# A change to a kernel

A Trainium2 kernel in Tile for eight cores. Each change is traced through the code before it is run; then its result is given, and at the end why.

## The inputs

From the reference program:

~~~python
kernel_name = 'mk_sandwich_d2_jaxref_r8_17ba9d'
~~~

The reference program's inputs, by name, type and shape, before any split over the cores:

~~~text
L0_attn_x: bfloat16 [8, 512, 128]
L0_attn_Wq: bfloat16 [128, 128]
L0_attn_Wk: bfloat16 [128, 128]
L0_attn_Wv: bfloat16 [128, 128]
L0_attn_Wu: bfloat16 [128, 128]
L0_attn_bu: bfloat16 [128]
L0_ffn_router_ln_scale: bfloat16 [128]
L0_ffn_router_ln_bias: bfloat16 [128]
L0_ffn_router_w: bfloat16 [8, 128]
L0_ffn_router_b: bfloat16 [8]
L0_ffn_expert_ln_scale: bfloat16 [8, 128]
L0_ffn_expert_ln_bias: bfloat16 [8, 128]
L0_ffn_w1: bfloat16 [8, 512, 128]
L0_ffn_b1: bfloat16 [8, 512]
L0_ffn_w2: bfloat16 [8, 128, 512]
L0_ffn_b2: bfloat16 [8, 128]
L1_attn_W_q: bfloat16 [128, 128]
L1_attn_W_k: bfloat16 [32, 128]
L1_attn_W_v: bfloat16 [32, 128]
L1_attn_W_o: bfloat16 [128, 128]
L1_ffn_W_r: bfloat16 [128, 128]
L1_ffn_W_k: bfloat16 [128, 128]
L1_ffn_W_v: bfloat16 [128, 128]
L1_ffn_mu_r: bfloat16 [128]
L1_ffn_mu_k: bfloat16 [128]
~~~

## The kernel

This version passes the check below. Parts that the changes do not touch are left out, as marked.

~~~python
from contextlib import ExitStack
import numpy as np
from concourse import mybir
F32 = mybir.dt.float32
BF = mybir.dt.bfloat16
FP = mybir.dt.float16
I32 = mybir.dt.int32
ALU = mybir.AluOpType
ACT = mybir.ActivationFunctionType
AX = mybir.AxisListType
GROUP = [list(range(8))]
NWARM = 26
LIMIT0 = 9.5
LIMIT1 = 60.0
SCALE0 = float(128.0 ** -0.5)
SCALE1 = float(8.0 ** -0.5)
def input_shard_spec():
    return {"L0_attn_x": (("core_a", "core_b", "hbm"), None, None)}
def _table():
    j = np.arange(64, dtype=np.float32)
    theta = (1.0 / np.power(np.float32(10000.0), j / np.float32(64))).astype(np.float32)
    ang = np.arange(512, dtype=np.float32)[:, None] * theta[None, :]
    c, sn = np.cos(ang), np.sin(ang)
    cc = np.concatenate([c, c], 1).reshape(4, 128, 128).transpose(1, 0, 2).reshape(128, 512)
    ss = np.concatenate([-sn, sn], 1).reshape(4, 128, 128).transpose(1, 0, 2).reshape(128, 512)
    iota = np.tile(np.arange(8, dtype=np.float32), (128, 2))
    return np.concatenate([cc, ss, iota], 1).astype(np.float16)
READY = dict(x0=2100, x1=2500, wk=2000, wq=2300, wv=2500, vec=6000, wun=4000, rbp=7000, eyeb=1500, headf=2200, w1T=11000, w2T=15000, b2p=15500, l1w=18500, tab=19500)
LATENCY = {
    ("P", "D"): 200, ("P", "A"): 200, ("P", "P"): 0, ("P", "G"): 200,
    ("D", "P"): 150, ("D", "D"): 130, ("D", "G"): 160, ("D", "A"): 150,
    ("A", "P"): 175, ("A", "D"): 220, ("A", "A"): 0, ("A", "G"): 200, ("A", "S"): 150,
    ("G", "D"): 75, ("G", "P"): 150, ("G", "G"): 100, ("G", "A"): 150,
    ("D", "S"): 150, ("G", "S"): 150, ("S", "S"): 0, ("S", "D"): 0, ("S", "P"): 0, ("S", "G"): 0,
}
class VT:
    def __init__(self, kind):
        self.kind, self.base = kind, None
    def ap(self, shape, dt):
        a = self.base
        if dt != a.dtype:
            a = a.bitcast(dt)
        a = a[0:shape[0], 0:int(np.prod(shape[1:]))]
        if len(shape) == 3:
            return a.rearrange("p (a b) -> p a b", b=shape[2])
        if len(shape) == 4:
            return a.rearrange("p (a b c) -> p a b c", b=shape[2], c=shape[3])
        return a
class Op:
    def __init__(self, eng, dur, fn, r, w, lag, table):
        self.eng, self.dur, self.fn, self.lag, self.table = eng, dur, fn, lag, table
        self.vts = [k for k in list(r) + list(w) if isinstance(k, VT)]
        self.preds, self.succs = {}, []
        self.start = None
# ... lines 55 to 73 left out
def list_schedule(ops, slots, t0):
# ... lines 75 to 77 left out
    last = {}
# ... lines 79 to 82 left out
    engine = {}
# ... lines 84 to 87 left out
    while ready:
# ... lines 89 to 113 left out
        engine[op.eng] = t + op.dur
# ... lines 115 to 124 left out
        for sx in op.succs:
            waiting[sx] -= 1
            if not waiting[sx]:
                ready.append(sx)
    assert len(order) == len(ops)
    return sorted(order, key=lambda o: o.start)
class K:
    def __init__(self, tc, ins, outs):
        self.tc, self.nc, self.ins, self.out = tc, tc.nc, ins, outs[0]
    def consts(self):
        nc, per = self.nc, self.per
        g = nc.gpsimd
        def t(shape, dt, name, val=None, eng=None):
            r = per.tile(shape, dt, name=name)
            if val is not None:
                (eng or g).memset(r[:], val)
            return r
        self.eyeb = t([128, 128], BF, "eyeb", 1.0)
        g.affine_select(out=self.eyeb[:], in_=self.eyeb[:], pattern=[[-1, 128]], base=0, channel_multiplier=1, compare_op=ALU.is_equal, fill=0.0)
        self.mhalf = t([128, 4], F32, "mhalf", -0.5)
        self.ebase = t([128, 2], F32, "ebase", float(np.e))
        self.eps = t([128, 24, 2, 6], F32, "eps", 0.0, nc.vector)
        nc.vector.memset(self.eps[:, :, 1, 2:3], 128.0 * 1e-5)
        self.eps4 = t([128, 4, 2, 6], F32, "eps4", 0.0, nc.vector)
        nc.vector.memset(self.eps4[:, :, 1, 2:3], 128.0 * 4e-5)
        self.headf = t([128, 16], F32, "headf", 1.0)
        g.affine_select(out=self.headf[:], in_=self.headf[:], pattern=[[-8, 16]], base=0, channel_multiplier=1, compare_op=ALU.is_ge, fill=0.0)
        g.affine_select(out=self.headf[:], in_=self.headf[:], pattern=[[8, 16]], base=7, channel_multiplier=-1, compare_op=ALU.is_ge, fill=0.0)
        self.va0 = t([128, 4, 16, 9], FP, "va0", 1.0, nc.vector)
        self.b1p = per.tile([128, 8, 512], BF, name="b1p")
    def consts2(self):
        nc, per = self.nc, self.per
        g = nc.gpsimd
        def t(shape, dt, name, val, key):
            r = per.tile(shape, dt, name=name)
            self.op("G", 100 + int(0.9 * np.prod(shape[1:])) // (2 if dt != F32 else 1), lambda: g.memset(r[:], val), [], [key])
            return r
        self.eyem = per.tile([128, 128], BF, name="eyem")
        self.op("G", 230, lambda: g.tensor_copy(self.eyem[:], self.eyeb[:]), ["eyeb"], ["eyem"])
        self.op("G", 135, lambda: g.memset(self.eyem[0:1, :], -1.0), ["eyem"], ["eyem"])
        self.row0 = t([128, 128], BF, "row0", 0.0, "row0")
        self.op("G", 135, lambda: g.memset(self.row0[0:1, :], 1.0), ["row0"], ["row0"])
        self.xh = per.tile([128, 4, 128], FP, name="xh")
        self.op("G", 60, lambda: g.memset(self.xh[:, :, 0:1], 1.0), [], ["xh1"])
        self.gb = t([128, 4, 128], BF, "gb", 0.0, "gbz")
        self.op("G", 3700, lambda: g.memset(self.b1p[:], 0.0), [], ["b1z"])
        self.op("S", 50, lambda: nc.sync.dma_start(out=self.b1p[0:1, :, :], in_=self.ins["L0_ffn_b1"][None, :, :]), ["b1z", "tab"], ["b1p"], lag=2500)
        self.headb = per.tile([128, 16], BF, name="headb")
        self.op("G", 136, lambda: g.tensor_copy(self.headb[:], self.headf[:]), ["headf"], ["headb"])
# ... lines 174 to 177 left out
    def load_weights(self):
        nc, ins, per = self.nc, self.ins, self.per
        self.x = per.tile([128, 4, 128], BF, name="x")
        xs = ins["L0_attn_x"][0, :, :].rearrange("(i p) f -> p i f", p=128)
        self.wn = {}
        def nat(key, rows, eng):
            t = per.tile([rows, 128], BF, name="n_" + key)
            eng.dma_start(out=t[:], in_=ins[key][:, :])
            self.wn[key] = t
# ... lines 187 to 191 left out
        self.wz = per.tile([128, 512], BF, name="wz")
# ... lines 193 to 196 left out
        self.bup = per.tile([128, 128], BF, name="bup")
        nc.vector.memset(self.bup[:], 0.0)
        self.rbp = per.tile([128, 8], BF, name="rbp")
        nc.vector.memset(self.rbp[:], 0.0)
        self.b2p = per.tile([128, 128], BF, name="b2p")
        nc.vector.memset(self.b2p[:], 0.0)
        self.vec = per.tile([28, 128], BF, name="vec")
# ... lines 204 to 212 left out
        self.w1T = per.tile([128, 4096], BF, name="w1T")
        self.w2T = per.tile([128, 4, 1024], BF, name="w2T")
# ... lines 215 to 224 left out
        self.tab = per.tile([128, 1040], FP, name="tab")
        nc.sync.dma_start(out=self.tab[:], in_=nc.inline_tensor(arr, name="rope_tab")[:])
        self.cc = self.tab[:, 0:512].rearrange("p (i f) -> p i f", i=4)
        self.ss = self.tab[:, 512:1024].rearrange("p (i f) -> p i f", i=4)
        self.iota = self.tab[:, 1024:1040].rearrange("p (j e) -> p j e", j=2)
    def buf(self, name, shape, dt):
        if name not in self.bufs:
            self.bufs[name] = self.per.tile(shape, dt, name="b_" + name)
        return self.bufs[name]
    def setup(self):
        ps = self.psum
        pairs = [ps.tile([128, 1024], F32, name="pair%d" % n) for n in range(2)]
        singles = [ps.tile([128, 512], F32, name="single%d" % n) for n in range(4)]
        self.bufs, self.rec = {}, None
        self.pool = {
            "S": [p[:] for p in pairs],
            "B": [p[:] for p in singles],
            "P": [self.per.tile([128, 1024], FP, name="P%d" % n)[:] for n in range(8)],
# ... lines 243 to 256 left out
        self.gates = b("gates", [128, 4, 8], F32)
# ... lines 258 to 261 left out
    def vt(self, kind):
        v = VT(kind if kind != "O" else "B")
        if self.rec is None:
            if kind == "O":
                v.base = self.pool["B"][3]
            else:
                n = self.ring[kind] = self.ring.get(kind, -1) + 1
                v.base = self.pool[kind][n % (3 if kind == "B" else len(self.pool[kind]))]
        return v
    def op(self, eng, dur, fn, r=(), w=(), lag=0, table=None):
        if self.rec is None:
            fn()
        else:
            self.rec.append((Op(eng, dur, fn, r, w, lag, table), list(r), list(w)))
    def tw(self, dst, key, wkey, rkey):
        nc = self.nc
        w = self.wn[key]
        r = w.shape[0]
        v = self.vt("B")
        self.op("P", 60, lambda: nc.tensor.transpose(v.ap([128, r], BF), w[:], self.eyeb[0:r, 0:r]), [rkey], [v])
        self.op("D", 131, lambda: nc.vector.tensor_copy(dst, v.ap([128, r], BF)), [v], [wkey])
    def prep_a(self):
        nc, per = self.nc, self.per
        vec, mm = nc.vector, nc.tensor.matmul
        self.wu = wu = per.tile([128, 128], BF, name="wu")
        self.vT = vT = per.tile([128, 28], BF, name="vT")
        self.A = A = per.tile([128, 9, 128], BF, name="A")
        wr = per.tile([128, 8], F32, name="wr")
        self.wr2 = wr2 = per.tile([128, 2, 8], FP, name="wr2")
        self.w1 = w1 = per.tile([128, 8, 512], FP, name="w1")
        v = self.vt("B")
        self.op("P", 60, lambda: nc.tensor.transpose(v.ap([128, 28], BF), self.vec[:], self.eyeb[0:28, 0:28]), ["vec"], [v])
        self.op("D", 80, lambda: vec.tensor_copy(vT[:], v.ap([128, 28], BF)), [v], ["vT"])
        self.tw(wu[:], "L0_attn_Wu", "wu", "wun")
        self.op("D", 700, lambda: vec.tensor_tensor(out=A[:], in0=self.eyem[:].unsqueeze(1).to_broadcast([128, 9, 128]), in1=vT[:, 0:9].unsqueeze(2).to_broadcast([128, 9, 128]), op=ALU.mult), ["vT", "eyem"], ["A"])
        self.op("D", 80, lambda: vec.tensor_copy(A[:, :, 0], vT[:, 9:18]), ["vT"], ["A"])
        p = self.vt("B")
        self.op("P", 60, lambda: mm(p.ap([128, 8], F32), lhsT=A[:, 8, :], rhs=vT[:, 20:28], start=True, stop=True), ["A", "vT"], [p])
        self.op("D", 80, lambda: vec.tensor_tensor(out=wr[:], in0=p.ap([128, 8], F32), in1=self.rbp[:], op=ALU.add), [p, "rbp"], ["wr"])
        self.op("D", 80, lambda: vec.tensor_copy(wr2[:, 0, :], wr[:]), ["wr"], ["wr2"])
        self.op("D", 80, lambda: vec.tensor_tensor(out=wr2[:, 1, :], in0=wr[:], in1=wr2[:, 0, :], op=ALU.subtract), ["wr", "wr2"], ["wr2"])
        for e in range(8):
            self.prep_w1(e)
    def prep_w1(self, e):
        nc = self.nc
        v = self.vt("B")
        self.op("P", 230, lambda: nc.tensor.matmul(v.ap([128, 512], F32), lhsT=self.A[:, e, :], rhs=self.w1T[:, 512 * e:512 * e + 512], start=True, stop=True), ["A", "w1T"], [v])
        self.op("D", 602, lambda: nc.vector.tensor_tensor(out=self.w1[:, e, :], in0=v.ap([128, 512], F32), in1=self.b1p[:, e, :], op=ALU.add), [v, "b1p"], ["w1_%d" % (e // 2)])
    def prep_b(self):
        nc, per = self.nc, self.per
        vec = nc.vector
        self.wq1 = wq1 = per.tile([128, 192], BF, name="wq1")
        self.wk1 = wk1 = per.tile([128, 4, 4, 8], BF, name="wk1")
        self.wf = wf = per.tile([128, 512], BF, name="wf")
        mu = per.tile([128, 4], F32, name="mu")
        self.wmix = wmix = per.tile([128, 4, 128], FP, name="wmix")
        self.tw(wq1[:, 128:160], "L1_attn_W_k", "wq1k", "l1w")
        self.tw(wq1[:, 160:192], "L1_attn_W_v", "wq1v", "l1w")
        self.tw(wq1[:, 0:128], "L1_attn_W_q", "wq1q", "l1w")
        self.op("D", 110, lambda: vec.tensor_copy(wk1[:], wq1[:, 128:160].rearrange("k (g d) -> k g d", g=4).unsqueeze(2).to_broadcast([128, 4, 4, 8])), ["wq1k"], ["wk1"])
        for n, k in enumerate(("attn_W_o", "ffn_W_r", "ffn_W_k", "ffn_W_v")):
            self.tw(wf[:, 128 * n:128 * n + 128], "L1_" + k, "wf%d" % n, "l1w")
        self.op("D", 70, lambda: vec.tensor_copy(mu[:, 0:2], self.vT[:, 18:20]), ["vT"], ["mu"])
        self.op("D", 70, lambda: vec.tensor_scalar(out=mu[:, 2:4], in0=mu[:, 0:2], scalar1=-1.0, scalar2=1.0, op0=ALU.mult, op1=ALU.add), ["mu"], ["mu2"])
        for k in range(4):
            self.op("D", 160, lambda k=k: vec.tensor_scalar(out=wmix[:, k, :], in0=wf[:, 128 * (1 + k % 2):128 * (2 + k % 2)], scalar1=mu[:, k:k + 1], scalar2=None, op0=ALU.mult), ["mu", "mu2", "wf%d" % (1 + k % 2)], ["wmix"])
    def stats(self, src, rkey, name, st, slot=None, pre=None):
        vec = self.nc.vector
        mv = self.buf("mv" + name, [128, 2], F32)
        rs = self.buf("rs" + name, [128, 1], F32)
        self.op("D", 202, lambda: vec.bn_stats(out=st[:, 0, :], in_=src()), [rkey], ["st" + name])
        self.op("D", 81, lambda: vec.bn_aggr(out=mv[:], in_=st), ["st" + name], ["mv" + name])
        var, key = mv[:, 1:2], "mv" + name
        if pre is not None:
            ve = self.buf("ve" + name, [128, 1], F32)
            self.op("D", 69, lambda: vec.tensor_scalar(out=ve[:], in0=mv[:, 1:2], scalar1=pre[0], scalar2=pre[1], op0=ALU.mult, op1=ALU.add), ["mv" + name], ["ve" + name])
            var, key = ve[:], "ve" + name
        self.op("G", 505, lambda: self.nc.gpsimd.tensor_tensor(out=rs[:], in0=var, in1=self.mhalf[:, 0:1], op=ALU.pow), [key], ["rs" + name])
        return mv, rs
    def norm(self, dst, src, mv, rs, name, rkeys, wkey):
        self.op("D", 256, lambda: self.nc.vector.tensor_scalar(out=dst, in0=src, scalar1=mv[:, 0:1], scalar2=rs[:], op0=ALU.subtract, op1=ALU.mult), rkeys + ["mv" + name, "rs" + name], [wkey])
    def shift(self, i, n, mv, rs, name):
        g = self.nc.gpsimd
        c = self.cs[:, 3 * i + n:3 * i + n + 1]
        self.op("G", 144, lambda: g.tensor_tensor(out=c, in0=mv[:, 0:1], in1=rs[:], op=ALU.mult), ["mv" + name, "rs" + name], ["cs%d_%d" % (i, n)])
        if n:
            p = self.cs[:, 3 * i + n - 1:3 * i + n]
            self.op("G", 144, lambda: g.tensor_tensor(out=c, in0=c, in1=p, op=ALU.add), ["cs%d_%d" % (i, n), "cs%d_%d" % (i, n - 1)], ["cs%d_%d" % (i, n)])
    def transp(self, dst, src, rkey, wkey, dt=FP, rk2=None):
        nc = self.nc
        v = self.vt("B")
        eye = self.eyeh if dt == FP else self.eyeb
        self.op("P", 60, lambda: nc.tensor.transpose(v.ap([128, 128], dt), src, eye[:]), [rkey], [v])
        self.op("D", 131, lambda: nc.vector.tensor_copy(dst, v.ap([128, 128], dt)), [v, rk2], [wkey])
    def head0(self):
        nc, per = self.nc, self.per
        vec, mm = nc.vector, nc.tensor.matmul
        b = self.buf
        self.wqkv = wqkv = per.tile([128, 384], BF, name="wqkv")
        self.eyeh = b("eyeh", [128, 128], FP)
        self.head4, self.gm = b("head4", [128, 4], F32), b("gm", [128, 4], F32)
        self.headm, self.gmm = b("headm", [128, 4, 128], FP), b("gmm", [128, 4, 128], FP)
# ... lines 364 to 366 left out
        self.op("D", 102, lambda: vec.tensor_copy(self.eyeh[:], self.eyeb[:]), ["eyeb"], ["eyeh"])
# ... lines 368 to 370 left out
        self.op("D", 335, lambda: vec.tensor_copy(self.headm[:], self.head4[:].unsqueeze(2).to_broadcast([128, 4, 128])), ["head4"], ["headm"])
        wp = self.vt("B")
        def tr(n, k):
            return lambda: nc.tensor.transpose(wp.ap([128, 384], BF)[:, 128 * n:128 * n + 128], self.wn["L0_attn_W" + k][:], self.eyeb[:])
# ... lines 375 to 378 left out
        self.op("P", 107, lambda: nc.tensor.transpose(wp2.ap([128, 128], BF), self.wn["L0_attn_Wv"][:], self.eyeb[:]), ["wv", "eyeb"], [wp2])
        self.op("A", 158, lambda: nc.scalar.activation(wqkv[:, 256:384], wp2.ap([128, 128], BF), ACT.Copy), [wp2], ["wvT"])
        for j in range(2):
# ... lines 382 to 386 left out
            self.op("G", 664, lambda rs=rs, mv=mv: nc.gpsimd.tensor_tensor(out=rs[:], in0=mv[:, :, 1], in1=self.mhalf[:, 0:2], op=ALU.pow), ["hmv%d_0" % j, "hmv%d_1" % j], ["hrs%d" % j])
            for a in range(2):
                i = 2 * j + a
                self.op("D", 223, lambda i=i, a=a, mv=mv, rs=rs: vec.tensor_scalar(out=self.xn[:, i, :], in0=self.x[:, i, :], scalar1=mv[:, a, 0:1], scalar2=rs[:, a:a + 1], op0=ALU.subtract, op1=ALU.mult), ["hrs%d" % j], ["xn%d" % i])
# ... lines 391 to 394 left out
                self.op("P", 60, lambda a=a, i=2 * j + a, px=px: nc.tensor.transpose(px.ap([128, 256], FP)[:, 128 * a:128 * a + 128], self.xn[:, i, :], self.eyeh[:]), ["xn%d" % (2 * j + a), "eyeh"], [px])
# ... lines 396 to 398 left out
            self.op("D", 330, lambda pk=pk, sl=sl: vec.tensor_copy(self.k0[:, sl], pk.ap([128, 256], F32)), [pk], ["k0_%d" % j])
            if j == 0:
                self.op("A", 160, lambda pq=pq: nc.scalar.activation(self.q0[:, 0:128], pq.ap([128, 256], F32)[:, 0:128], ACT.Copy), [pq], ["q0_0"])
                self.op("D", 198, lambda pq=pq: vec.tensor_copy(self.q0[:, 128:256], pq.ap([128, 256], F32)[:, 128:256]), [pq], ["q0_1"])
            else:
                self.op("D", 330, lambda pq=pq: vec.tensor_copy(self.q0[:, 256:512], pq.ap([128, 256], F32)), [pq], ["q0_2", "q0_3"])
# ... lines 405 to 407 left out
            def vproj(pv=pv, j=j):
                for a in range(2):
                    i = 2 * j + a
                    mm(pv.ap([128, 2, 128], F32)[:, a, :], lhsT=self.xnT[:, 128 * i:128 * i + 128], rhs=wqkv[:, 256:384], start=True, stop=True)
            self.op("P", 120, vproj, ["xnT%d" % j, "wvT"], [pv])
            self.op("D", 330, lambda pv=pv, j=j: vec.tensor_copy(self.va0[:, 2 * j:2 * j + 2, :, 0:8], pv.ap([128, 2, 128], F32).rearrange("p i (h d) -> p i h d", h=16)), [pv], ["va0_%d" % j])
        self.unsafe0()
        for j in range(2):
            self.kmask(j, range(2, 4))
        for i in range(1, 4):
            self.qmask(self.qm0, self.q0, i, "q0_%d" % i, "qm0_%d" % i, self.headok)
        self.op("D", 335, lambda: vec.tensor_copy(self.gmm[:], self.gm[:].unsqueeze(2).to_broadcast([128, 4, 128])), ["gm"], ["gmm"])
    def kmask(self, j, groups):
        nc = self.nc
        sl = slice(256 * j, 256 * j + 256)
        for g in groups:
            gk, gm = ("gm", self.gm) if g < 2 else ("gmok", self.gmok)
            dst, src, m = self.km0[:, g, sl], self.k0[:, sl], gm[:, g:g + 1]
            if j == 0 and g == 0:
                self.op("A", 400, lambda dst=dst, src=src, m=m: nc.scalar.activation(dst, src, ACT.Copy, scale=m), ["k0_0", "gm"], ["km0_%d_%d" % (g, j)])
            else:
                self.op("D", 130, lambda dst=dst, src=src, m=m: nc.vector.tensor_scalar(out=dst, in0=src, scalar1=m, scalar2=None, op0=ALU.mult), ["k0_%d" % j, gk], ["km0_%d_%d" % (g, j)])
    def qmask(self, qm, q, i, rkey, wkey, mask=None):
        m = self.headm if mask is None else mask
        self.op("D", 335, lambda: self.nc.vector.tensor_tensor(out=qm[:, i, :, :], in0=m[:], in1=q[:, 128 * i:128 * i + 128].unsqueeze(1).to_broadcast([128, 4, 128]), op=ALU.mult), [rkey, "headm" if mask is None else "headok"], [wkey])
    def unsafe0(self):
        nc = self.nc
        vec = nc.vector
# ... lines 436 to 440 left out
            self.op("D", 340, lambda a=a: vec.tensor_tensor(out=sq[:, a, :], in0=self.qk0[:, a, :], in1=self.qk0[:, a, :], op=ALU.mult), k, ["sqx%d" % a])
            self.op("P", 220, lambda a=a, v=v: nc.tensor.matmul(v.ap([16, 512], F32), lhsT=self.headb[:], rhs=sq[:, a, :], start=True, stop=True), ["sqx%d" % a, "headb"], [v])
            self.op("D", 598, lambda a=a, v=v: vec.reduce_max(m[:, a:a + 1], v.ap([16, 512], F32), axis=AX.X), [v], ["nmx%d" % a])
        c = self.vt("B")
        self.op("D", 70, lambda: vec.tensor_scalar(out=bad, in0=m[:, 0:1], scalar1=m[:, 1:2], scalar2=LIMIT0 * LIMIT0 * 128.0, op0=ALU.mult, op1=ALU.is_gt), ["nmx0", "nmx1", "badz"], ["bad0"])
        self.op("P", 60, lambda: nc.tensor.matmul(c.ap([128, 1], F32), lhsT=self.ones[0:16, :], rhs=bad, start=True, stop=True), ["bad0", "ones"], [c])
        self.op("D", 70, lambda: vec.tensor_scalar(out=ok[:], in0=c.ap([128, 1], F32), scalar1=0.5, scalar2=None, op0=ALU.is_lt), [c], ["okx"])
        self.op("D", 70, lambda: vec.tensor_scalar(out=self.gmok[:], in0=self.gm[:], scalar1=ok[:], scalar2=None, op0=ALU.mult), ["okx", "gm"], ["gmok"])
        self.op("D", 195, lambda: vec.tensor_scalar(out=self.headok[:], in0=self.headm[:], scalar1=ok[:], scalar2=None, op0=ALU.mult), ["okx", "headm"], ["headok"])
    def unsafe1(self, i):
        nc = self.nc
        vec = nc.vector
# ... lines 453 to 457 left out
        self.op("G", 500, lambda: nc.gpsimd.tensor_tensor(out=sq[:], in0=self.qk1[:, :, ts], in1=self.qk1[:, :, ts], op=ALU.mult), ["q1_" + t, "k1_" + t], ["sq" + t])
        v, c = self.vt("B"), self.vt("B")
        self.op("P", 110, lambda: nc.tensor.matmul(v.ap([16, 2, 128], F32), lhsT=self.headb[:], rhs=sq[:], start=True, stop=True), ["sq" + t, "headb"], [v])
# ... lines 461 to 463 left out
            self.op("D", 70, lambda: vec.tensor_tensor(out=m[:], in0=m[:], in1=p[:], op=ALU.max), ["nm" + t, "nm%d" % (i - 1)], ["nm" + t])
        self.op("D", 70, lambda: vec.tensor_scalar(out=bad, in0=m[:, 0:1], scalar1=m[:, 1:2], scalar2=LIMIT1 * LIMIT1 * 8.0, op0=ALU.mult, op1=ALU.is_gt), ["nm" + t, "badz"], ["bad1_" + t])
        self.op("P", 60, lambda: nc.tensor.matmul(c.ap([128, 1], F32), lhsT=self.ones[0:16, :], rhs=bad, start=True, stop=True), ["bad1_" + t, "ones"], [c])
        self.op("D", 70, lambda: vec.tensor_scalar(out=ok[:], in0=c.ap([128, 1], F32), scalar1=0.5, scalar2=None, op0=ALU.is_lt), [c], ["ok" + t])
        hk = self.buf("hk" + t, [128, 4], F32)
        self.op("D", 70, lambda: vec.tensor_scalar(out=hk[:], in0=self.head4[:], scalar1=ok[:], scalar2=None, op0=ALU.mult), ["ok" + t, "head4"], ["hk" + t])
# ... lines 470 to 480 left out
        def send():
            recv = self.coll.sems[4]
            inc = self.coll.remote_dma_broadcast_einops(allf[:], mine[:], remote_sem=recv, repeat="R p f -> S p R f")
            self.coll.wait_inc(recv, inc, acquire=[allf[:]])
# ... lines 485 to 487 left out
    def slots_attn(self, layer, i):
# ... lines 489 to 492 left out
        O = self.vt("O")
        for hg in range(2):
            for c in cs:
# ... lines 496 to 506 left out
                def front(hg=hg, c=c, s=s):
                    sc = s.ap([128, 2, 4, 128], F32)
                    for gg in range(2):
                        mm(sc[:, gg, :, :], lhsT=km[:, 2 * hg + gg, 128 * c:128 * c + 128], rhs=qm[:, i, :, :], start=True, stop=True)
                def back(hg=hg, c=c, p=p, first=first, last=last):
                    o, P = O.ap([128, 144], F32), p.ap([128, 8, 128], dt)
                    for n in range(8):
                        h = 8 * hg + n
                        mm(o[:, 9 * h:9 * h + 9], lhsT=P[:, n, :], rhs=va[:, c, h if layer == 0 else h // 4, :], start=(first and n == 0), stop=(last and n == 7))
                def causal(p=p):
                    P = p.ap([128, 8, 128], dt)
                    nc.gpsimd.affine_select(out=P, in_=P, pattern=[[0, 8], [1, 128]], base=0, channel_multiplier=-1, compare_op=ALU.is_ge, fill=0.0)
                self.op("P", 430, front, kk + ["qm%d_%d" % (layer, i)], [s])
                self.op("A", 904, lambda s=s, p=p, scale=scale: nc.scalar.activation(p.ap([128, 1024], dt), s.ap([128, 1024], F32), ACT.Exp, scale=scale), [s], [p, "ACTSEQ"], table="exp")
                if diag:
                    self.op("G", 1010, causal, [p], [p])
                if layer == 0 and i == 0 and hg == 0:
                    self.op("D", 330, lambda p=p: nc.vector.tensor_scalar(out=p.ap([128, 1024], FP), in0=p.ap([128, 1024], FP), scalar1=65504.0, scalar2=None, op0=ALU.min), [p], [p])
                self.op("P", 290, back, [p, vk], [O])
        return O
    def slots_moe(self, i):
        nc = self.nc
        mm = nc.tensor.matmul
        xT = self.xhT[:, 128 * i:128 * i + 128]
        a_ = self.macc[:, i, :]
        for ep in range(4):
            s, p, y = self.vt("S"), self.vt("P"), self.vt("B")
            def front(ep=ep, s=s):
                ph = s.ap([128, 8, 128], F32)
                for n in range(8):
                    mm(ph[:, n, :], lhsT=self.w1[:, 2 * ep + n // 4, 128 * (n % 4):128 * (n % 4) + 128], rhs=xT, start=True, stop=True)
            def back(ep=ep, p=p, y=y):
                hT, yy = p.ap([128, 8, 128], BF), y.ap([128, 2, 128], F32)
                for n in range(8):
                    e, c = 2 * ep + n // 4, n % 4
                    mm(yy[:, n // 4, :], lhsT=hT[:, n, :], rhs=self.w2T[:, c, 128 * e:128 * e + 128], start=(c == 0), stop=(c == 3))
            self.op("P", 450, front, ["w1_%d" % ep, "xhT%d" % i], [s])
            self.op("A", 904, lambda s=s, p=p: nc.scalar.activation(p.ap([128, 1024], BF), s.ap([128, 1024], F32), ACT.Gelu), [s], [p, "ACTSEQ"], table="gelu")
            self.op("P", 450, back, [p, "w2T"], [y])
            for a in range(2):
                e = 2 * ep + a
                self.op("D", 263, lambda a=a, e=e, y=y: nc.vector.scalar_tensor_tensor(out=a_, in0=y.ap([128, 2, 128], F32)[:, a, :], scalar=self.gates[:, i, e:e + 1], in1=a_, op0=ALU.mult, op1=ALU.add), [y, "gates%d" % i, "macc%d" % i], ["macc%d" % i])
    def attn_safe(self, layer, i):
        nc = self.nc
        vec = nc.vector
        O = self.vt("O")
# ... lines 553 to 556 left out
        for h in range(16):
# ... lines 558 to 560 left out
            if layer == 1:
                sm2 = self.buf("sm2", [128, 512], F32)
                vec.tensor_copy(sm2[:, 0:ns], sc[:, 0:ns])
                vec.tensor_tensor(out=sm2[:, ns - 128:ns], in0=sm2[:, ns - 128:ns], in1=self.cts[:], op=ALU.add)
                sc = sm2
            mx = self.buf("smx", [128, 1], F32)
            vec.reduce_max(mx[:], sc[:, 0:ns], axis=AX.X)
            vec.tensor_scalar(out=mx[:], in0=mx[:], scalar1=-(SCALE0, SCALE1)[layer], scalar2=None, op0=ALU.mult)
            P = self.vt("P").ap([128, 512], FP)
            nc.scalar.activation(P[:, 0:ns], sc[:, 0:ns], ACT.Exp, bias=mx[:], scale=(SCALE0, SCALE1)[layer])
            PT = self.vt("P").ap([128, 512], FP)
            for c in range(nch):
                self.transp(PT[:, 128 * c:128 * c + 128], P[:, 128 * c:128 * c + 128], None, None)
            for c in range(nch):
                rhs = va[:, c, h if layer == 0 else h // 4, :]
                nc.tensor.matmul(o[:, 9 * h:9 * h + 9], lhsT=PT[:, 128 * c:128 * c + 128], rhs=rhs, start=(c == 0), stop=(c == nch - 1))
        return O
    def post_attn(self, layer, i, O, w, bias, xin, xout, last=False):
        nc = self.nc
        vec, mm = nc.vector, nc.tensor.matmul
        t = "%d_%d" % (layer, i)
        On = self.buf("On" + t, [128, 128], FP)
        OT = self.buf("OT" + t, [128, 128], FP)
        rec = self.buf("rec" + t, [128, 16], F32)
        ysb = self.buf("ysb" + t, [128, 128], F32)
        ov = lambda: O.ap([128, 144], F32).rearrange("p (h e) -> p h e", e=9)
        self.op("D", 165, lambda: vec.reciprocal(rec[:], ov()[:, :, 8]), [O], ["rec" + t])
        self.op("D", 202, lambda: vec.tensor_tensor(out=On[:].rearrange("p (h d) -> p h d", d=8), in0=ov()[:, :, 0:8], in1=rec[:].unsqueeze(2).to_broadcast([128, 16, 8]), op=ALU.mult), [O, "rec" + t], ["On" + t])
        self.transp(OT[:], On[:], "On" + t, "OT" + t)
        py = self.vt("B")
        def proj():
            mm(py.ap([128, 128], F32), lhsT=OT[:], rhs=w, start=True, stop=bias is None)
            if bias is not None:
                mm(py.ap([128, 128], F32), lhsT=self.row0[:], rhs=bias, start=False, stop=True)
        self.op("P", 120 if bias is not None else 60, proj, ["OT" + t] + (["wu", "row0"] if layer == 0 else ["wf0"]), [py])
        src, key = (lambda: py.ap([128, 128], F32)), py
        if not last:
            self.op("D", 198, lambda: vec.tensor_copy(ysb[:], py.ap([128, 128], F32)), [py], ["ysb" + t])
            src, key = (lambda: ysb[:]), "ysb" + t
        n = "pa" + t
        mv, rs = self.stats(src, key, n, self.eps[:, 4 + 4 * layer + i, :, :])
        xk = "x%d_%d" % (2 * layer + 1, i)
        self.op("D", 263, lambda: vec.scalar_tensor_tensor(out=xout, in0=src(), scalar=rs[:], in1=xin, op0=ALU.mult, op1=ALU.add), [key, "rs" + n, "x%d_%d" % (2 * layer, i)], [xk])
        self.shift(i, 2 * layer, mv, rs, n)
    def pre_moe(self, i):
        nc = self.nc
        vec, mm, g_ = nc.vector, nc.tensor.matmul, nc.gpsimd
        t = "%d" % i
        b = self.buf
        x1 = self.x1[:, i, :]
        n = "pm" + t
        st = b("stp" + t, [128, 1, 6], F32)
        mv, rs = self.stats(lambda: x1, "x1_" + t, n, st[:], pre=(1.0 + 1e-6, 1e-11))
        self.norm(self.xh[:, i, 1:128], self.x1[:, i, 1:128], mv, rs, n, ["x1_" + t, "xh1"], "xh" + t)
        xT = self.xhT[:, 128 * i:128 * i + 128]
        self.transp(xT, self.xh[:, i, :], "xh" + t, "xhT" + t)
        pl = self.vt("B")
        l2, lg = b("l2" + t, [128, 2, 8], F32), b("lg" + t, [128, 8], F32)
        mx, ix = b("mx8" + t, [128, 8], F32), b("ix8" + t, [128, 8], mybir.dt.uint32)
        d, ixf, eq, g = b("d12" + t, [128, 1], F32), b("ixf" + t, [128, 2], F32), b("eq" + t, [128, 2, 8], F32), b("g12" + t, [128, 2], F32)
        self.op("P", 60, lambda: mm(pl.ap([128, 16], F32), lhsT=xT, rhs=self.wr2[:].rearrange("k a e -> k (a e)"), start=True, stop=True), ["xhT" + t, "wr2"], [pl])
        self.op("D", 81, lambda: vec.tensor_copy(l2[:].rearrange("p a e -> p (a e)"), pl.ap([128, 16], F32)), [pl], ["l2" + t])
        self.op("D", 77, lambda: vec.tensor_tensor(out=lg[:], in0=l2[:, 0, :], in1=l2[:, 1, :], op=ALU.add), ["l2" + t], ["lg" + t])
        self.op("D", 284, lambda: vec.max_with_indices(mx[:], ix[:], lg[:]), ["lg" + t], ["mx" + t])
        self.op("D", 69, lambda: vec.tensor_tensor(out=d[:], in0=mx[:, 1:2], in1=mx[:, 0:1], op=ALU.subtract), ["mx" + t], ["d" + t])
        self.op("G", 505, lambda: g_.tensor_tensor(out=d[:], in0=self.ebase[:, 0:1], in1=d[:], op=ALU.pow), ["d" + t], ["d" + t])
        self.op("D", 70, lambda: vec.tensor_copy(ixf[:], ix[:, 0:2]), ["mx" + t], ["ixf" + t])
        self.op("D", 85, lambda: vec.tensor_tensor(out=eq[:], in0=self.iota, in1=ixf[:].unsqueeze(2).to_broadcast([128, 2, 8]), op=ALU.is_equal), ["ixf" + t, "tab"], ["eq" + t])
        self.op("D", 69, lambda: vec.tensor_scalar(out=g[:, 0:1], in0=d[:], scalar1=1.0, scalar2=None, op0=ALU.add), ["d" + t], ["g" + t])
        self.op("D", 75, lambda: vec.reciprocal(g[:, 0:1], g[:, 0:1]), ["g" + t], ["g" + t])
        self.op("D", 69, lambda: vec.tensor_tensor(out=g[:, 1:2], in0=d[:], in1=g[:, 0:1], op=ALU.mult), ["d" + t, "g" + t], ["g" + t])
        self.op("D", 85, lambda: vec.tensor_tensor(out=eq[:], in0=eq[:], in1=g[:].unsqueeze(2).to_broadcast([128, 2, 8]), op=ALU.mult), ["eq" + t, "g" + t], ["eq" + t])
        self.op("D", 77, lambda: vec.tensor_tensor(out=self.gates[:, i, :], in0=eq[:, 0, :], in1=eq[:, 1, :], op=ALU.add), ["eq" + t], ["gates" + t])
        self.op("D", 73, lambda: vec.tensor_copy(self.gb[:, i, 0:8], self.gates[:, i, :]), ["gates" + t, "gbz"], ["gb" + t])
        gT = b("gT" + t, [128, 128], BF)
        self.transp(gT[:], self.gb[:, i, :], "gb" + t, "gT" + t, BF)
        pa = self.vt("B")
        self.op("P", 60, lambda: mm(pa.ap([128, 128], F32), lhsT=gT[:], rhs=self.b2p[:], start=True, stop=True), ["gT" + t, "b2p"], [pa])
        self.op("D", 198, lambda: vec.tensor_copy(self.macc[:, i, :], pa.ap([128, 128], F32)), [pa], ["macc" + t])
    def pre1(self, i):
        nc = self.nc
        vec, mm = nc.vector, nc.tensor.matmul
        t = "%d" % i
        b = self.buf
        ts = slice(128 * i, 128 * i + 128)
        x2 = self.x2[:, i, :]
        n = "qa" + t
        mv, rs = self.stats(lambda: self.macc[:, i, :], "macc" + t, n, self.eps[:, 12 + i, :, :])
        self.op("D", 263, lambda rs=rs: vec.scalar_tensor_tensor(out=x2, in0=self.macc[:, i, :], scalar=rs[:], in1=self.x1[:, i, :], op0=ALU.mult, op1=ALU.add), ["macc" + t, "rs" + n, "x1_" + t], ["x2_" + t])
        self.shift(i, 1, mv, rs, n)
        n = "qb" + t
# ... lines 652 to 660 left out
        def proj():
            a = pp.ap([128, 288], F32)
            mm(a[:, 128:256], lhsT=self.wq1[:, 0:128], rhs=xrT[:], start=True, stop=True)
            mm(a[:, 0:128], lhsT=self.wk1[:].rearrange("k g r d -> k (g r d)"), rhs=xrT[:], start=True, stop=True)
            mm(a[:, 256:288], lhsT=xrT[:], rhs=self.wq1[:, 160:192], start=True, stop=True)
# ... lines 666 to 674 left out
    def ffn(self, i):
        nc = self.nc
        vec, mm = nc.vector, nc.tensor.matmul
        t = "%d" % i
        b = self.buf
        c0 = 128 * i + 2
        x3 = self.x3[:, i, :]
        n = "fa" + t
        mv, rs = self.stats(lambda: x3, "x3_" + t, n, self.eps[:, 20 + i, :, :])
        xn, kr, ka = b("xn3" + t, [128, 128], FP), b("kr" + t, [128, 128], BF), b("ka" + t, [128, 128], BF)
        x3c, r, u = b("x3c" + t, [128, 128], F32), b("rg" + t, [128, 128], F32), b("u" + t, [128, 128], F32)
        self.norm(xn[:], x3, mv, rs, n, ["x3_" + t], "xn3" + t)
        self.op("D", 196, lambda: vec.tensor_scalar(out=x3c[:], in0=x3, scalar1=self.cs[:, 3 * i + 2:3 * i + 3], scalar2=None, op0=ALU.subtract), ["x3_" + t, "cs%d_2" % i], ["x3c" + t])
        self.transp(self.xfT[:, c0:c0 + 128], xn[:], "xn3" + t, "xfT" + t, rk2="xfTz")
        cur, prv = self.xfT[:, c0:c0 + 128], self.xfT[:, c0 - 1:c0 + 127]
        pk, pr, po = self.vt("B"), self.vt("B"), self.vt("B")
        def fk():
            mm(pk.ap([128, 128], F32), lhsT=self.wmix[:, 1, :], rhs=cur, start=True, stop=False)
            mm(pk.ap([128, 128], F32), lhsT=self.wmix[:, 3, :], rhs=prv, start=False, stop=True)
        def fr():
            mm(pr.ap([128, 128], F32), lhsT=cur, rhs=self.wmix[:, 0, :], start=True, stop=False)
            mm(pr.ap([128, 128], F32), lhsT=prv, rhs=self.wmix[:, 2, :], start=False, stop=True)
        keys = ["xfT" + t, "wmix"] + (["xfT%d" % (i - 1)] if i else [])
        self.op("P", 120, fk, keys, [pk])
        self.op("P", 120, fr, keys, [pr])
        self.op("D", 198, lambda: vec.tensor_scalar(out=kr[:], in0=pk.ap([128, 128], F32), scalar1=0.0, scalar2=None, op0=ALU.max), [pk], ["kr" + t])
        self.op("D", 102, lambda: vec.tensor_tensor(out=ka[:], in0=kr[:], in1=kr[:], op=ALU.mult), ["kr" + t], ["ka" + t])
        self.op("A", 158, lambda: nc.scalar.activation(r[:], pr.ap([128, 128], F32), ACT.Tanh, scale=0.5), [pr], ["rg" + t], table="exp")
        self.op("P", 60, lambda: mm(po.ap([128, 128], F32), lhsT=ka[:], rhs=self.wf[:, 384:512], start=True, stop=True), ["ka" + t, "wf3"], [po])
        self.op("D", 202, lambda: vec.scalar_tensor_tensor(out=u[:], in0=r[:], scalar=1.0, in1=po.ap([128, 128], F32), op0=ALU.add, op1=ALU.mult), ["rg" + t, po], ["u" + t])
        n = "fb" + t
        mv, rs = self.stats(lambda: u[:], "u" + t, n, self.eps4[:, i, :, :])
        self.op("D", 196, lambda: vec.tensor_scalar(out=u[:], in0=u[:], scalar1=mv[:, 0:1], scalar2=None, op0=ALU.subtract), ["u" + t, "mv" + n], ["u" + t])
        self.op("D", 263, lambda: vec.scalar_tensor_tensor(out=self.stage[:, i, :], in0=u[:], scalar=rs[:], in1=x3c[:], op0=ALU.mult, op1=ALU.add), ["u" + t, "rs" + n, "x3c" + t], ["stage" + t])
    def send(self, i):
        nc = self.nc
        dst = self.every[:, :, i, :]
        def go():
            recv = self.coll.sems[i]
            inc = self.coll.remote_dma_broadcast_einops(dst, self.stage[:, i, :], remote_sem=recv, repeat="R p f -> S p R f")
            self.coll.wait_inc(recv, inc, acquire=[dst])
        self.op("G", 200, go, ["stage%d" % i, "open"], ["every%d" % i], lag=2000)
        self.op("S", 400, lambda: nc.sync.dma_start(out=self.out[:, 128 * i:128 * i + 128, :].rearrange("r p f -> p r f"), in_=dst), ["every%d" % i], ["out%d" % i])
    def post0(self, i, O):
        self.post_attn(0, i, O, self.wu[:], self.bup[:], self.x[:, i, :], self.x1[:, i, :])
        self.pre_moe(i)
    def post1(self, i, O):
        self.post_attn(1, i, O, self.wf[:, 0:128], None, self.x2[:, i, :], self.x3[:, i, :], i == 3)
        self.ffn(i)
        self.send(i)
    def fast(self):
        nc = self.nc
        self.rec = []
        self.consts2()
        self.head0()
        stack = ExitStack()
        def guard():
            nc.vector.tensor_copy(self.allf[:].rearrange("p r f -> p (r f)"), self.x1[:, 0, 0:16])
            nc.vector.tensor_copy(self.every[:, :, :, 0], self.x1[:, 0, 0:32].rearrange("p (r i) -> p r i", r=8))
        def opening():
            self.coll = stack.enter_context(self.tc.collective(replica_groups=GROUP, shared_outs=[self.every[:], self.allf[:]], sems=5))
        O = self.slots_attn(0, 0)
        self.prep_a()
        self.post0(0, O)
        self.op("D", 160, guard, ["x1_0"], ["guard"])
        self.op("G", 1000, opening, ["guard"], ["open"])
        for i in range(1, 4):
            self.post0(i, self.slots_attn(0, i))
        self.prep_b()
        for i in range(4):
            self.slots_moe(i)
            self.pre1(i)
        O = [self.slots_attn(1, i) for i in range(4)]
        for i in range(4):
            if i == 2:
                self.agree()
            self.post1(i, O[i])
        rec, self.rec = self.rec, None
        depend(rec, dict(READY, **{"wz%d" % n: 620 + (427 * n if n < 13 else 427 * 13 + 213 * (n - 13)) for n in range(NWARM)}))
        for op in list_schedule([o for o, _, _ in rec], self.pool, 600):
            op.fn()
        stack.close()
    def safe(self):
        nc = self.nc
        self.cts = self.per.tile([128, 128], F32, name="cts")
# ... lines 760 to 770 left out
def kernel(tc, ins, outs):
# ... lines 772 to 776 left out
    ):
        k.setup()
        E = mybir.EngineType
# ... lines 780 to 786 left out
~~~

## The check

Each version is built for the chip and then run in the instruction-level simulator with its race detector on. The run must end, and the outputs must be finite and agree with the reference within bounds. A version can fail by a data race, a semaphore race, a deadlock, NaN or inf, wrong values, a read of memory that it has not written, or a refusal by the build. The simulator fills memory that was never written with NaN and refuses most reads of bytes that still belong to an earlier tile. Tile gives a tile its slot at its first write; tiles of one tag take their slots in the order in which the code first writes them, while other ready work may be reordered; a deadlock over slots is found when the kernel is built.

## Change 1, to the kernel above

~~~diff
--- before.py
+++ after.py
@@ -25,7 +25,7 @@
     ss = np.concatenate([-sn, sn], 1).reshape(4, 128, 128).transpose(1, 0, 2).reshape(128, 512)
     iota = np.tile(np.arange(8, dtype=np.float32), (128, 2))
     return np.concatenate([cc, ss, iota], 1).astype(np.float16)
-READY = dict(x0=2100, x1=2500, wk=2000, wq=2300, wv=2500, vec=6000, wun=4000, rbp=7000, eyeb=1500, headf=2200, w1T=11000, w2T=15000, b2p=15500, l1w=18500, tab=19500)
+READY = dict(x0=2100, x1=2500, wk=2000, wq=2300, wv=2500, vec=6000, wun=4000, rbp=7000, eyeb=1500, headf=2200, w1T=15700, w2T=19600, b2p=20000, l1w=22000, tab=23000)
 LATENCY = {
     ("P", "D"): 200, ("P", "A"): 200, ("P", "P"): 0, ("P", "G"): 200,
     ("D", "P"): 150, ("D", "D"): 130, ("D", "G"): 160, ("D", "A"): 150,
@@ -143,6 +143,8 @@
         g.affine_select(out=self.eyeb[:], in_=self.eyeb[:], pattern=[[-1, 128]], base=0, channel_multiplier=1, compare_op=ALU.is_equal, fill=0.0)
         self.mhalf = t([128, 4], F32, "mhalf", -0.5)
         self.ebase = t([128, 2], F32, "ebase", float(np.e))
+        self.mone = t([128, 2], F32, "mone", 1.0, nc.vector)
+        nc.vector.memset(self.mone[:, 0:1], -1.0)
         self.eps = t([128, 24, 2, 6], F32, "eps", 0.0, nc.vector)
         nc.vector.memset(self.eps[:, :, 1, 2:3], 128.0 * 1e-5)
         self.eps4 = t([128, 4, 2, 6], F32, "eps4", 0.0, nc.vector)
@@ -293,10 +295,12 @@
         self.op("P", 60, lambda: nc.tensor.transpose(v.ap([128, 28], BF), self.vec[:], self.eyeb[0:28, 0:28]), ["vec"], [v])
         self.op("D", 80, lambda: vec.tensor_copy(vT[:], v.ap([128, 28], BF)), [v], ["vT"])
         self.tw(wu[:], "L0_attn_Wu", "wu", "wun")
-        self.op("D", 700, lambda: vec.tensor_tensor(out=A[:], in0=self.eyem[:].unsqueeze(1).to_broadcast([128, 9, 128]), in1=vT[:, 0:9].unsqueeze(2).to_broadcast([128, 9, 128]), op=ALU.mult), ["vT", "eyem"], ["A"])
-        self.op("D", 80, lambda: vec.tensor_copy(A[:, :, 0], vT[:, 9:18]), ["vT"], ["A"])
+        g_ = nc.gpsimd
+        for e in [8] + list(range(8)):
+            self.op("G", 320, lambda e=e: g_.tensor_tensor(out=A[:, e, :], in0=self.eyem[:], in1=vT[:, e:e + 1].to_broadcast([128, 128]), op=ALU.mult), ["vT", "eyem"], ["A%d" % e])
+            self.op("G", 136, lambda e=e: g_.tensor_copy(A[:, e, 0:1], vT[:, 9 + e:10 + e]), ["vT", "A%d" % e], ["A%d" % e])
         p = self.vt("B")
-        self.op("P", 60, lambda: mm(p.ap([128, 8], F32), lhsT=A[:, 8, :], rhs=vT[:, 20:28], start=True, stop=True), ["A", "vT"], [p])
+        self.op("P", 60, lambda: mm(p.ap([128, 8], F32), lhsT=A[:, 8, :], rhs=vT[:, 20:28], start=True, stop=True), ["A8", "vT"], [p])
         self.op("D", 80, lambda: vec.tensor_tensor(out=wr[:], in0=p.ap([128, 8], F32), in1=self.rbp[:], op=ALU.add), [p, "rbp"], ["wr"])
         self.op("D", 80, lambda: vec.tensor_copy(wr2[:, 0, :], wr[:]), ["wr"], ["wr2"])
         self.op("D", 80, lambda: vec.tensor_tensor(out=wr2[:, 1, :], in0=wr[:], in1=wr2[:, 0, :], op=ALU.subtract), ["wr", "wr2"], ["wr2"])
@@ -305,7 +309,7 @@
     def prep_w1(self, e):
         nc = self.nc
         v = self.vt("B")
-        self.op("P", 230, lambda: nc.tensor.matmul(v.ap([128, 512], F32), lhsT=self.A[:, e, :], rhs=self.w1T[:, 512 * e:512 * e + 512], start=True, stop=True), ["A", "w1T"], [v])
+        self.op("P", 230, lambda: nc.tensor.matmul(v.ap([128, 512], F32), lhsT=self.A[:, e, :], rhs=self.w1T[:, 512 * e:512 * e + 512], start=True, stop=True), ["A%d" % e, "w1T"], [v])
         self.op("D", 602, lambda: nc.vector.tensor_tensor(out=self.w1[:, e, :], in0=v.ap([128, 512], F32), in1=self.b1p[:, e, :], op=ALU.add), [v, "b1p"], ["w1_%d" % (e // 2)])
     def prep_b(self):
         nc, per = self.nc, self.per
@@ -416,7 +420,7 @@
             self.kmask(j, range(2, 4))
         for i in range(1, 4):
             self.qmask(self.qm0, self.q0, i, "q0_%d" % i, "qm0_%d" % i, self.headok)
-        self.op("D", 335, lambda: vec.tensor_copy(self.gmm[:], self.gm[:].unsqueeze(2).to_broadcast([128, 4, 128])), ["gm"], ["gmm"])
+        self.op("G", 1000, lambda: nc.gpsimd.tensor_copy(self.gmm[:], self.gm[:].unsqueeze(2).to_broadcast([128, 4, 128])), ["gm"], ["gmm"])
     def kmask(self, j, groups):
         nc = self.nc
         sl = slice(256 * j, 256 * j + 256)
@@ -521,7 +525,7 @@
                 if diag:
                     self.op("G", 1010, causal, [p], [p])
                 if layer == 0 and i == 0 and hg == 0:
-                    self.op("D", 330, lambda p=p: nc.vector.tensor_scalar(out=p.ap([128, 1024], FP), in0=p.ap([128, 1024], FP), scalar1=65504.0, scalar2=None, op0=ALU.min), [p], [p])
+                    self.op("G", 2730, lambda p=p: nc.gpsimd.tensor_scalar(out=p.ap([128, 1024], FP), in0=p.ap([128, 1024], FP), scalar1=65504.0, scalar2=None, op0=ALU.min), [p], [p])
                 self.op("P", 290, back, [p, vk], [O])
         return O
     def slots_moe(self, i):
@@ -575,14 +579,13 @@
                 rhs = va[:, c, h if layer == 0 else h // 4, :]
                 nc.tensor.matmul(o[:, 9 * h:9 * h + 9], lhsT=PT[:, 128 * c:128 * c + 128], rhs=rhs, start=(c == 0), stop=(c == nch - 1))
         return O
-    def post_attn(self, layer, i, O, w, bias, xin, xout, last=False):
+    def post_attn(self, layer, i, O, w, bias, xin, xout):
         nc = self.nc
         vec, mm = nc.vector, nc.tensor.matmul
         t = "%d_%d" % (layer, i)
         On = self.buf("On" + t, [128, 128], FP)
         OT = self.buf("OT" + t, [128, 128], FP)
         rec = self.buf("rec" + t, [128, 16], F32)
-        ysb = self.buf("ysb" + t, [128, 128], F32)
         ov = lambda: O.ap([128, 144], F32).rearrange("p (h e) -> p h e", e=9)
         self.op("D", 165, lambda: vec.reciprocal(rec[:], ov()[:, :, 8]), [O], ["rec" + t])
         self.op("D", 202, lambda: vec.tensor_tensor(out=On[:].rearrange("p (h d) -> p h d", d=8), in0=ov()[:, :, 0:8], in1=rec[:].unsqueeze(2).to_broadcast([128, 16, 8]), op=ALU.mult), [O, "rec" + t], ["On" + t])
@@ -594,9 +597,6 @@
                 mm(py.ap([128, 128], F32), lhsT=self.row0[:], rhs=bias, start=False, stop=True)
         self.op("P", 120 if bias is not None else 60, proj, ["OT" + t] + (["wu", "row0"] if layer == 0 else ["wf0"]), [py])
         src, key = (lambda: py.ap([128, 128], F32)), py
-        if not last:
-            self.op("D", 198, lambda: vec.tensor_copy(ysb[:], py.ap([128, 128], F32)), [py], ["ysb" + t])
-            src, key = (lambda: ysb[:]), "ysb" + t
         n = "pa" + t
         mv, rs = self.stats(src, key, n, self.eps[:, 4 + 4 * layer + i, :, :])
         xk = "x%d_%d" % (2 * layer + 1, i)
@@ -615,23 +615,22 @@
         xT = self.xhT[:, 128 * i:128 * i + 128]
         self.transp(xT, self.xh[:, i, :], "xh" + t, "xhT" + t)
         pl = self.vt("B")
-        l2, lg = b("l2" + t, [128, 2, 8], F32), b("lg" + t, [128, 8], F32)
+        lg = b("lg" + t, [128, 8], F32)
         mx, ix = b("mx8" + t, [128, 8], F32), b("ix8" + t, [128, 8], mybir.dt.uint32)
         d, ixf, eq, g = b("d12" + t, [128, 1], F32), b("ixf" + t, [128, 2], F32), b("eq" + t, [128, 2, 8], F32), b("g12" + t, [128, 2], F32)
         self.op("P", 60, lambda: mm(pl.ap([128, 16], F32), lhsT=xT, rhs=self.wr2[:].rearrange("k a e -> k (a e)"), start=True, stop=True), ["xhT" + t, "wr2"], [pl])
-        self.op("D", 81, lambda: vec.tensor_copy(l2[:].rearrange("p a e -> p (a e)"), pl.ap([128, 16], F32)), [pl], ["l2" + t])
-        self.op("D", 77, lambda: vec.tensor_tensor(out=lg[:], in0=l2[:, 0, :], in1=l2[:, 1, :], op=ALU.add), ["l2" + t], ["lg" + t])
+        self.op("D", 95, lambda: vec.reduce_sum(lg[:], pl.ap([128, 2, 8], F32).rearrange("p a e -> p e a"), axis=AX.X), [pl], ["lg" + t])
         self.op("D", 284, lambda: vec.max_with_indices(mx[:], ix[:], lg[:]), ["lg" + t], ["mx" + t])
-        self.op("D", 69, lambda: vec.tensor_tensor(out=d[:], in0=mx[:, 1:2], in1=mx[:, 0:1], op=ALU.subtract), ["mx" + t], ["d" + t])
+        self.op("G", 144, lambda: g_.tensor_tensor(out=d[:], in0=mx[:, 1:2], in1=mx[:, 0:1], op=ALU.subtract), ["mx" + t], ["d" + t])
         self.op("G", 505, lambda: g_.tensor_tensor(out=d[:], in0=self.ebase[:, 0:1], in1=d[:], op=ALU.pow), ["d" + t], ["d" + t])
-        self.op("D", 70, lambda: vec.tensor_copy(ixf[:], ix[:, 0:2]), ["mx" + t], ["ixf" + t])
-        self.op("D", 85, lambda: vec.tensor_tensor(out=eq[:], in0=self.iota, in1=ixf[:].unsqueeze(2).to_broadcast([128, 2, 8]), op=ALU.is_equal), ["ixf" + t, "tab"], ["eq" + t])
-        self.op("D", 69, lambda: vec.tensor_scalar(out=g[:, 0:1], in0=d[:], scalar1=1.0, scalar2=None, op0=ALU.add), ["d" + t], ["g" + t])
-        self.op("D", 75, lambda: vec.reciprocal(g[:, 0:1], g[:, 0:1]), ["g" + t], ["g" + t])
-        self.op("D", 69, lambda: vec.tensor_tensor(out=g[:, 1:2], in0=d[:], in1=g[:, 0:1], op=ALU.mult), ["d" + t, "g" + t], ["g" + t])
-        self.op("D", 85, lambda: vec.tensor_tensor(out=eq[:], in0=eq[:], in1=g[:].unsqueeze(2).to_broadcast([128, 2, 8]), op=ALU.mult), ["eq" + t, "g" + t], ["eq" + t])
-        self.op("D", 77, lambda: vec.tensor_tensor(out=self.gates[:, i, :], in0=eq[:, 0, :], in1=eq[:, 1, :], op=ALU.add), ["eq" + t], ["gates" + t])
-        self.op("D", 73, lambda: vec.tensor_copy(self.gb[:, i, 0:8], self.gates[:, i, :]), ["gates" + t, "gbz"], ["gb" + t])
+        self.op("G", 136, lambda: g_.tensor_copy(ixf[:], ix[:, 0:2]), ["mx" + t], ["ixf" + t])
+        self.op("G", 160, lambda: g_.tensor_tensor(out=eq[:], in0=self.iota, in1=ixf[:].unsqueeze(2).to_broadcast([128, 2, 8]), op=ALU.is_equal), ["ixf" + t, "tab"], ["eq" + t])
+        self.op("G", 144, lambda: g_.tensor_tensor(out=g[:, 0:1], in0=d[:], in1=self.mone[:, 1:2], op=ALU.add), ["d" + t], ["g" + t])
+        self.op("G", 505, lambda: g_.tensor_tensor(out=g[:, 0:1], in0=g[:, 0:1], in1=self.mone[:, 0:1], op=ALU.pow), ["g" + t], ["g" + t])
+        self.op("G", 144, lambda: g_.tensor_tensor(out=g[:, 1:2], in0=d[:], in1=g[:, 0:1], op=ALU.mult), ["d" + t, "g" + t], ["g" + t])
+        self.op("G", 160, lambda: g_.tensor_tensor(out=eq[:], in0=eq[:], in1=g[:].unsqueeze(2).to_broadcast([128, 2, 8]), op=ALU.mult), ["eq" + t, "g" + t], ["eq" + t])
+        self.op("G", 144, lambda: g_.tensor_tensor(out=self.gates[:, i, :], in0=eq[:, 0, :], in1=eq[:, 1, :], op=ALU.add), ["eq" + t], ["gates" + t])
+        self.op("G", 140, lambda: g_.tensor_copy(self.gb[:, i, 0:8], self.gates[:, i, :]), ["gates" + t, "gbz"], ["gb" + t])
         gT = b("gT" + t, [128, 128], BF)
         self.transp(gT[:], self.gb[:, i, :], "gb" + t, "gT" + t, BF)
         pa = self.vt("B")
@@ -719,7 +718,7 @@
         self.post_attn(0, i, O, self.wu[:], self.bup[:], self.x[:, i, :], self.x1[:, i, :])
         self.pre_moe(i)
     def post1(self, i, O):
-        self.post_attn(1, i, O, self.wf[:, 0:128], None, self.x2[:, i, :], self.x3[:, i, :], i == 3)
+        self.post_attn(1, i, O, self.wf[:, 0:128], None, self.x2[:, i, :], self.x3[:, i, :])
         self.ffn(i)
         self.send(i)
     def fast(self):
~~~

### Trace

1. Hunks in order.
- `READY`: new estimated times for w1T, w2T, b2p, l1w, tab.
- `consts`: new tile `mone` [128, 2] F32, all 1.0, then column 0 set to -1.0.
- `prep_a`: the two Vector ops that filled `A` become 18 GpSimd ops with keys `A0`..`A8`; the router matmul reads `A8`.
- `prep_w1`: its key is now `A%d` of e.
- `head0`: the `gmm` copy moves to GpSimd.
- `slots_attn`: the clamp at 65504 moves to GpSimd, for layer 0, i = 0.
- `post_attn`: `last` and the `ysb` copy go; statistics and residual read `py` in PSUM.
- `pre_moe`: `l2` and its add become one `reduce_sum` from PSUM; subtract, index copy, compare, gate arithmetic and the `gb` copy move to GpSimd, with the reciprocal as a power of -1.
- `post1`: drops the last argument.

2. `READY` goes into `depend(rec, dict(READY, ...))` and feeds the planned start times. The values are not real waits; Tile derives semaphores from the accesses of the functions called in `op.fn()`. They can move the emitted order, so the question is whether a changed order breaks slot assignment; step 9 takes that up.

3. `mone`: is every byte written before it is read? `t([128, 2], F32, "mone", 1.0, nc.vector)` fills both columns, then `memset(self.mone[:, 0:1], -1.0)` overwrites column 0. The readers use `mone[:, 1:2]` as the addend 1.0 and `mone[:, 0:1]` as the exponent -1.0. The overlap of the two memsets and the cross-engine reads are visible tile accesses, which Tile orders. The tile is 8 bytes per partition, and eight `ysb` buffers of 512 bytes each leave, so space shrinks.

4. `A`, first trip e = 8: `tensor_tensor(out=A[:, 8, :], in0=eyem, in1=vT[:, 8:9].to_broadcast([128, 128]))`, then `A[:, 8, 0:1]` from `vT[:, 17:18]`. The old code multiplied `vT[:, 0:9]` over nine blocks and copied `vT[:, 9:18]` into column 0, so e = 8 takes the same columns. Then e = 0 uses columns 0 and 9, e = 4 uses 4 and 13, the last, e = 7, uses 7 and 16. `vT` is [128, 28], in range.
Can the column copy land before the product? It lists `A%d` as read and written, and the bytes overlap, so both the list scheduler and Tile see the edge. The Trainium skill says that a Pool instruction can read stale bytes where another core wrote those partitions; both ops keep partition p on p, and what orders them is the edge that Tile sees.
All operands are bf16 in SBUF, so GpSimd may touch them. `prep_w1(e)` reads `A[:, e, :]` under `A%d` of the same e, and the router matmul reads block 8 under `A8`. No printed reader of key "A" remains.

5. `gmm`: source `gm` is F32 [128, 4], broadcast to [128, 4, 128]; output is fp16 in SBUF. The writer key "gmm" is unchanged. Its consumers are in left-out lines. Whichever engine they sit on among P, D, A, G, `LATENCY` has entries ("G","P"), ("G","D"), ("G","A") and ("G","G"), so no missing-key lookup follows from the move.

6. Clamp: `p` is of kind "P", and the pool "P" is `self.per.tile([128, 1024], FP, ...)`, thus SBUF and not PSUM; GpSimd is legal there. Does `back` still wait? The op reads and writes `[p]`, after the Exp that writes p and before `back` with `[p, vk]`. The edges A to G and G to P are both in `LATENCY`. The minimum with 65504.0 turns an overflowed fp16 value into a finite one on either engine. It runs only twice at most per chunk loop of tile 0, so other tiles are unaffected.

7. `post_attn`: `src` is now always `py.ap([128, 128], F32)`. Readers are `bn_stats(in_=src())`, with one PSUM input, and `scalar_tensor_tensor(in0=src(), scalar=rs[:], in1=xin)`. `xin` is `self.x`, an SBUF tile, for layer 0; for layer 1 it is `self.x2`, whose allocation is left out. The Trainium skill warns that a second PSUM tensor input on VectorE reads as zeros. Is `x2` in PSUM? The eight banks are used up: two pairs of [128, 1024] F32 take four, four singles take four, so `x2` cannot be another PSUM tile.
Is `py` released too early? `key` is the VT `py`; it appears in the reads of both `bn_stats` and the residual op, and `Op.vts` collects VTs from reads, so the slot is held to the residual. `proj` finishes its accumulation group before either reader. A later TensorE write into that bank overlaps the same tile, so Tile orders it after the last Vector read.
In the eager path, `vt("B")` cycles three singles; between allocation of `py` and the residual no other `vt` call occurs (`stats` only uses `buf`). The base stays intact.

8. `pre_moe`, the sum: `pl` gets 16 columns from `wr2` flattened `k (a e)`, column 8a + e. `pl.ap([128, 2, 8])` splits as a, e; "p a e -> p e a" makes a innermost, so `reduce_sum` over X gives pl[e] + pl[8 + e], the former sum. Output `lg` is F32 [128, 8], so no low-precision accumulation.
Gates: `d = mx[:, 1:2] - mx[:, 0:1]`, at most 0; `ebase` to the power d gives (0, 1]; g0 = d + 1 lies in (1, 2]; g0 to the power -1 is 1/(1 + d), finite; g1 = d times g0. This equals the two-way softmax as before.
In-place keys: subtract writes `d`, pow reads and writes `d`; g0 add, then pow in place, then g1 reads g0; all list the key. `ix` is uint32 and copied to F32 with values 0 to 7, exact; `iota` holds 0..7 in fp16, so the equality holds exactly. The copy, compare and multiply are SBUF only. `mx` covers `ix`, written in the same op, and `gb` still waits for "gbz".
Does the skill name an opcode limit for these GpSimd ops? The Trainium skill lists `tensor_copy` and elementwise work on GpSimd, but no table of ALU ops or mixed dtypes; `pow` with an F32 tensor exponent is used already on GpSimd in `stats`. The fp16-with-F32 `is_equal` is the form with least direct evidence.

9. Slot pressure. "B" has four singles shared by O, `py`, `y` and the small results. Could `py` held longer block itself? Its release needs bn_stats, bn_aggr, pow and the residual, none of which claims a VT, so a holder of `py` never waits on another slot.
Later gates matter for `y`: the MoE accumulation needs `gates%d` and `macc%d`, and `macc` needs B slots for the transpose and `pa`. If `y` tiles took all four before `macc` existed, scheduling could stall. "ACTSEQ" is written by every Exp and Gelu, and `slots_moe` is recorded after all layer-0 attention. For i = 0 the gate chain, about 2.5 µs on GpSimd, has the rest of attention to finish; for i = 3 twelve Gelus of 904 ns come first, near 11 µs. `list_schedule` is partly left out, so its own handling of full pools is not judged.

10. GpSimd order against the collective: `opening` waits on "guard", and `send` waits on "open" and its stage tile. The moved ops of `pre_moe` precede the MoE and layer 1 by data dependence, so none needs a remote wait to finish first. `agree` is partly left out, but its sequence is not altered.

11. Weighing: no certain fault was found. The riskiest new access is the direct PSUM read by the residual op; `[key, "rs" + n, ...]` with `key = py` keeps the bank, and only one PSUM input is present. Lesser doubts are the GpSimd compare of mixed types and slot planning in unseen lines. The forecast is that the version passes.

Verdict before the run: it passes the check (chance of passing: 86 in 100).

### Result

The version was refused by the build.

~~~text
AssertionError: tensor_tensor on nc.gpsimd: is_equal with in0 dt.float16, in1 dt.float32 and out dt.float32 has no Pool-engine datapath: with a floating-point out the Pool engine runs only pow, or add, subtract and mult on floating-point inputs (neuron-cc: NCC_IBIR766 "the Pool engine only supports pow/add/subtract/mult for float TensorTensor", or NCC_IXCG966 / NCC_IXCG083 when in0 is a 32- or 64-bit integer); use nc.vector.tensor_tensor
~~~

## Trying a fix

The message refuses a `tensor_tensor` on `nc.gpsimd` with `is_equal`, in0 float16, in1 float32 and out float32. In `pre_moe` that is the compare of `self.iota`, a view of the FP tile `tab`, with the F32 `ixf` into the F32 `eq`; change 1 moved it from Vector. With a floating-point output a `tensor_tensor` on the Pool engine takes only pow, or add, subtract and mult on floating-point inputs. Step 8 doubted the mixed types, but the operation is what is barred: an F32 `iota` would be refused too. A repair can take the same 0/1 values from an engine whose `tensor_tensor` compares, so this one line returns to Vector. The other moved `tensor_tensor` lines use subtract, add, mult or pow on floats, and the uint32 `ix` passes only through `tensor_copy`, so they stay.

~~~diff
--- before.py
+++ after.py
@@ -625,5 +625,5 @@
         self.op("G", 505, lambda: g_.tensor_tensor(out=d[:], in0=self.ebase[:, 0:1], in1=d[:], op=ALU.pow), ["d" + t], ["d" + t])
         self.op("G", 136, lambda: g_.tensor_copy(ixf[:], ix[:, 0:2]), ["mx" + t], ["ixf" + t])
-        self.op("G", 160, lambda: g_.tensor_tensor(out=eq[:], in0=self.iota, in1=ixf[:].unsqueeze(2).to_broadcast([128, 2, 8]), op=ALU.is_equal), ["ixf" + t, "tab"], ["eq" + t])
+        self.op("D", 85, lambda: vec.tensor_tensor(out=eq[:], in0=self.iota, in1=ixf[:].unsqueeze(2).to_broadcast([128, 2, 8]), op=ALU.is_equal), ["ixf" + t, "tab"], ["eq" + t])
         self.op("G", 144, lambda: g_.tensor_tensor(out=g[:, 0:1], in0=d[:], in1=self.mone[:, 1:2], op=ALU.add), ["d" + t], ["g" + t])
         self.op("G", 505, lambda: g_.tensor_tensor(out=g[:, 0:1], in0=g[:, 0:1], in1=self.mone[:, 0:1], op=ALU.pow), ["g" + t], ["g" + t])
~~~

The Vector form of this compare stood in the passing kernel with the same operands and types, so the refusal goes. `eq` now crosses from GpSimd to Vector and back; its keys and tile accesses order both hops, and `LATENCY` holds both pairs. No space is added. The clamp, the copy of `ix` and the `A8` product lie upstream of this compare's data or tile, so most were likely built already. What remains is a changed order with longer-held `py` slots. Chance of passing: 86 in 100.

The patched version passed the check.

The run confirms that the compare was the only obstacle in the simulated check; the patched version was not run on a chip. The patch cures the fault and gives up only the compare's place on GpSimd. The forecast's "`eq` now crosses from GpSimd to Vector and back" is false: `ixf` crosses to Vector, and `eq`, first written there, crosses to GpSimd. The printed code shows no other place to mend.

## Why change 1 failed

The case is decided by the op code of the compare, under the rule that the build itself states: a Pool `tensor_tensor` that writes floating point has a short list of arithmetic operations, and comparisons are not among them. Before the change the compare ran as `vec.tensor_tensor`, outside that rule. The assertion is raised when the lambda given to `self.op` is called and the instruction is built.

On a chip. The build refuses this version, so no program exists and nothing reaches a chip.

The trace in hindsight. Step 8 went wrong. It reached the exact instruction, "The fp16-with-F32 `is_equal` is the form with least direct evidence", and then let it go. It passed the op as "SBUF only" and noted that `pow` already ran on GpSimd; one op code's legality shows nothing about another's.

The printed code gave a signal: the GpSimd `tensor_tensor` calls of the passing kernel use pow, mult and add only, and its `is_equal` with `iota` stood on the Vector engine. GpSimd's `is_equal` appeared only as `compare_op` of `affine_select`, a different instruction.

Step 11 ranked the PSUM read of `py` as the riskiest access and the compare as a lesser doubt. The patched version keeps that read for every tile of both layers and passed, so what step 7 concluded about `py` held. Step 6's "twice at most per chunk loop" is not what the code says: the condition `i == 0 and hg == 0` gives one clamp per chunk c, and the lines that set the number of chunks are left out.

To carry over. When a `tensor_tensor` moves from the Vector engine to GpSimd, check its ALU op first: with a floating-point output the build accepts only pow, or add, subtract and mult on floating-point inputs, so a `tensor_tensor` comparison such as `is_equal` that writes floats must stay on the Vector engine.
